# A change to a kernel

A Trainium2 kernel in Tile. Each change is traced through the code before it is run; then its result is given, and at the end why.

## The inputs

The reference program's inputs, by name, type and shape:

~~~text
x: float32 [4, 1024, 256]
ctx_1024: float32 [4, 77, 256]
_lenS2: int32 [4]
L0_attn_ln_w: float32 [256]
L0_attn_ln_b: float32 [256]
L0_attn_Wq: float32 [256, 256]
L0_attn_Wk: float32 [256, 256]
L0_attn_Wv: float32 [256, 512]
L0_attn_conv_q: float32 [256, 4]
L0_attn_conv_k: float32 [256, 4]
L0_attn_conv_v: float32 [512, 4]
L0_attn_Wb: float32 [256, 4]
L0_attn_Wa: float32 [256, 4]
L0_attn_A_log: float32 [4]
L0_attn_dt_bias: float32 [4]
L0_attn_Wg: float32 [256, 512]
L0_attn_norm_w: float32 [128]
L0_attn_Wo: float32 [512, 256]
L0_xattn_Wq: float32 [256, 1024]
L0_xattn_Wk: float32 [256, 1024]
L0_xattn_Wv: float32 [256, 1024]
L0_xattn_Wo: float32 [1024, 256]
L0_xattn_q_norm_w: float32 [64]
L0_xattn_k_norm_w: float32 [64]
L0_ffn_router_w: float32 [8, 256]
L0_ffn_gate_w: float32 [8, 256, 512]
L0_ffn_gate_b: float32 [8, 512]
L0_ffn_up_w: float32 [8, 256, 512]
L0_ffn_up_b: float32 [8, 512]
L0_ffn_down_w: float32 [8, 512, 256]
L0_ffn_down_b: float32 [8, 256]
~~~

## The kernel

This version passes the check below. Parts that the changes do not touch are left out, as marked.

~~~python
from contextlib import ExitStack
from itertools import chain
import numpy as np
import concourse.bass as bass
import concourse.tile as tile
from concourse import mybir
from concourse._compat import with_exitstack
F32 = mybir.dt.float32
I32 = mybir.dt.int32
AF = mybir.ActivationFunctionType
ALU = mybir.AluOpType
AX = mybir.AxisListType
PSUM = bass.MemoryType.PSUM
P = 128
B, T, D = 4, 1024, 256
NS = T // P
KC = D // P
H, HK, HV = 4, 64, 128
DV = H * HV
NCH = (2 * D + DV) // P
NQK = 2 * D // P
KCONV = 4
HALO = KCONV - 1
XH, XD, SC = 16, 64, 77
XC = XH * XD // P
NE, FF = 8, 512
FC = FF // P
EPS = 1e-5
Q = 32
NQ = P // Q
NT = (2 * B * T + NE * (P - 1)) // P
STRIDE = B * T + P
NROW = NE * STRIDE + NE * P
EW = 2 * KC * FF + FC * D
B_G, B_U, B_D = 0, NE * FF, 2 * NE * FF
C_LNW, C_LNB = 0, KC
C_CONV = 2 * KC
C_XQ = C_CONV + NCH * KCONV
C_XK = C_XQ + 1
C_GB = C_XK + 1
C_UB = C_GB + NE * FC
NCOLS = C_UB + NE * FC
R_ALOG, R_DT, R_NW = 0, H, 2 * H
NROWS = 2 * H + HV
K_ID, K_LE, K_GT, K_NGE, K_ONE = range(5)
NSQ = 5
N_POS, N_PART, N_HEAD = 0, SC, SC + 1
N_LT = N_HEAD + 2
N_FREE = N_LT + NE * NE
N_STEP = N_FREE + NE
N_UNIT = N_STEP + max(NT, B * T // P)
NNARROW = N_UNIT + Q * Q // 2
# ... lines 53 to 74 left out
def kernel_body(ctx: ExitStack, tc: tile.TileContext, a: dict, out: bass.AP):
    nc = tc.nc
    mm = nc.tensor.matmul
    def bc(ap, shape):
        return ap.to_broadcast(shape)
    const = ctx.enter_context(tc.tile_pool(name="const", bufs=1))
    ps_pool = ctx.enter_context(tc.tile_pool(name="ps", bufs=8, space=PSUM))
    def bank(name):
        return ps_pool.tile([P, 512], F32, tag="bank", name=name)
    sq = const.tile([P, NSQ, P], F32, name="sq")
    nc.sync.dma_start(out=sq, in_=a["consts"])
    nw = const.tile([P, N_UNIT], F32, name="nw")
    nc.sync.dma_start(out=nw, in_=a["narrow"][:, 0:N_UNIT])
    cols = const.tile([P, NCOLS], F32, name="cols")
    nc.sync.dma_start(out=cols, in_=a["cols"])
    rows = const.tile([P, NROWS], F32, name="rows")
    nc.sync.dma_start(out=rows, in_=a["rows"])
    ident, le, gt, nge, ones = (sq[:, n, :] for n in (K_ID, K_LE, K_GT, K_NGE, K_ONE))
    rw = const.tile([P, KC, NE], F32, name="rw")
    nc.scalar.dma_start(out=rw, in_=a["rwT"].rearrange("(c p) e -> p c e", p=P))
    nhalf = const.tile([P, XH], F32, name="nhalf")
    nc.gpsimd.memset(nhalf, -0.5)
    phalf = const.tile([P, B], F32, name="phalf")
    nc.gpsimd.memset(phalf, 0.5)
    xg = tc.dram_tile([NROW, D], F32, name="xg")
    yg = tc.dram_tile([NT * P, D], F32, name="yg")
    bd = tc.dram_tile([2 * NE * FC, P], F32, name="bd")
    pbr = bank("pbr")
    nc.tensor.transpose(pbr[0 : 2 * NE * FC, 0:P], cols[:, C_GB:NCOLS], ident)
    br = const.tile([2 * NE * FC, P], F32, name="br")
    nc.vector.tensor_copy(br, pbr[0 : 2 * NE * FC, 0:P])
    nc.sync.dma_start(out=bd, in_=br)
    zero = const.tile([P, 1, D], F32, name="zero")
    nc.gpsimd.memset(zero, 0.0)
# ... lines 109 to 114 left out
    def tokens(i, src=None):
        if src is None:
            return xd[i * B * P : (i + 1) * B * P, :].rearrange("(b p) d -> p b d", b=B)
        return src[:, i * P : (i + 1) * P, :].rearrange("b p d -> p b d")
    def rsqrt(pool, src, n, eps, scale, name):
        r = pool.tile([P, n], F32, tag=name, name=name, bufs=4)
        nc.vector.tensor_scalar(r, src, scale, eps, ALU.mult, ALU.add)
        nc.gpsimd.tensor_tensor(r, r, nhalf[:, :n], ALU.pow)
        return r
    def layernorm(pool, dst, src, name):
        st = pool.tile([P, 6], F32, tag=f"st{name}", name=f"st{name}", bufs=4)
        mv = pool.tile([P, 2], F32, tag=f"mv{name}", name=f"mv{name}", bufs=4)
        nc.vector.bn_stats(st, src)
        nc.vector.bn_aggr(mv, st)
        r = rsqrt(pool, mv[:, 1:2], 1, EPS, 1.0, f"rs{name}")
        nc.vector.tensor_scalar(dst, src, mv[:, 0:1], r, ALU.subtract, ALU.mult)
    def interleave(*gens):
        gens = list(gens)
        while gens:
            for g in list(gens):
                if next(g, gens) is gens:
                    gens.remove(g)
    scan_scope, proj_scope = ExitStack(), ExitStack()
    wp = scan_scope.enter_context(tc.tile_pool(name="dw", bufs=1))
    wk = scan_scope.enter_context(tc.tile_pool(name="dwk", bufs=2))
    slab = scan_scope.enter_context(tc.tile_pool(name="dslab", bufs=3))
    pj = proj_scope.enter_context(tc.tile_pool(name="pj", bufs=1, side="right"))
    wqkv = pj.tile([P, KC, NCH * P], F32, name="wqkv")
    wba = pj.tile([P, KC, 2 * H], F32, name="wba")
# ... lines 144 to 150 left out
    wg = wp.tile([P, KC, DV], F32, name="wg")
    nc.scalar.dma_start(out=wg, in_=a["L0_attn_Wg"].rearrange("(c p) n -> p c n", p=P))
    wo = wp.tile([P, H, D], F32, name="wo")
# ... lines 154 to 156 left out
    nwc = wp.tile([P, 1], F32, name="nwc")
# ... lines 158 to 161 left out
    nega = pj.tile([P, H], F32, name="nega")
# ... lines 163 to 165 left out
    for b in range(B):
        s = wp.tile([P, 2, 2 * HV], F32, tag=f"state{b}", name=f"state{b}")
        nc.gpsimd.memset(s, 0.0)
        state.append(s)
    before = []
    def convolve(dst, c, nT):
        w0 = C_CONV + c * KCONV
        for j in range(2):
# ... lines 174 to 184 left out
            ch = dst[:, 2 * j : 2 * j + 2, :]
            nc.scalar.activation(ch, pre[:, :, 0:P], AF.Identity, scale=cols[:, w0 : w0 + 1])
            for n in range(1, KCONV):
                nc.vector.scalar_tensor_tensor(
# ... lines 189 to 191 left out
    def project(i, made):
        made["x"] = xi = slab.tile([P, B, D], F32, tag="xi", name="xi", bufs=3)
        nc.sync.dma_start(out=xi, in_=tokens(i, a["x"]))
        nT = slab.tile([P, KC, B, HALO + P], F32, tag="nT", name="nT")
        if i:
# ... lines 197 to 201 left out
        for b in range(B):
            n = pj.tile([P, D], F32, tag="nrm", name="nrm", bufs=4)
            layernorm(slab, n, xi[:, b, :], "a")
            nrm.append(n)
        for c in range(KC):
# ... lines 207 to 232 left out
        def small(name):
            return slab.tile([P, B, H], F32, tag=name, name=name)
        beta, za, u, s, s2, p, g = (small(n) for n in ("beta", "za", "u", "s", "s2", "p", "g"))
        nc.scalar.activation(beta, pba[:, :, 0:H], AF.Exp, scale=-1.0)
        nc.vector.tensor_tensor(
            za,
# ... lines 239 to 242 left out
        nc.vector.tensor_scalar_add(beta, beta, 1.0)
        nc.vector.reciprocal(beta, beta)
        nc.vector.scalar_tensor_tensor(u, za, -1.0, za, ALU.mult, ALU.max)
        nc.scalar.activation(u, u, AF.Exp, scale=-1.0)
        nc.vector.tensor_scalar_add(s, u, 2.0)
        nc.vector.reciprocal(s, s)
        nc.vector.tensor_tensor(s, s, u, ALU.mult)
        nc.vector.tensor_tensor(s2, s, s, ALU.mult)
# ... lines 251 to 268 left out
        ex = slab.tile([P, 3, B, H], F32, tag="ex", name="ex")
        nc.scalar.activation(ex.rearrange("p n b h -> p (n b h)"), pd[:, 0 : 3 * B * H], AF.Exp)
        el = slab.tile([P, B, 2], F32, tag="el", name="el")
# ... lines 272 to 275 left out
        qw = slab.tile([P, B, 2, H], F32, tag="qw", name="qw")
        nc.vector.tensor_copy(qw[:, :, 0, :], ex[:, 0])
        nc.vector.tensor_scalar_mul(qw[:, :, 1, :], ex[:, 0], -1.0)
        kq = [slab.tile([P, 2, B, P], F32, tag=f"kq{r}", name="kq", bufs=3) for r in range(2)]
        pss = bank("pss")
        for r in range(2):
            for n in range(2):
                yield from convolve(kq[r][:, n], (1 - n) * 2 + r, nT)
                sqr = wk.tile([P, B, P], F32, tag="sqr", name="sqr", bufs=3)
# ... lines 285 to 297 left out
        both = pss[:, 0 : 2 * B * H].rearrange("p (n b h) -> p n b h", n=2, b=B)
        nc.vector.tensor_scalar(eq, both[:, 1], 1e-6, EPS * HV * HK, ALU.add, ALU.mult)
        nc.vector.tensor_scalar_add(ik, both[:, 0], 1e-6)
        nc.vector.reciprocal(rk, ik)
        nc.gpsimd.tensor_tensor(ik, ik, bc(phalf.unsqueeze(2), [P, B, H]), ALU.pow)
        nc.vector.scalar_tensor_tensor(nb, beta, -1.0, rk, ALU.mult, ALU.mult)
        nc.vector.scalar_tensor_tensor(cd, ex[:, 1], -1.0, nb, ALU.mult, ALU.mult)
        made.update(nT=nT, kq=kq, g=g, nb=nb, cd=cd, ik=ik, eq=eq, el=el, qw=qw)
    def values(made):
        made["v"] = v = [slab.tile([P, B, P], F32, tag=f"v{c}", name="v", bufs=2) for c in range(H)]
        for c in range(H):
            yield from convolve(v[c], NQK + c, made["nT"])
    def work(name, shape, **kw):
        return wk.tile(shape, F32, tag=name, name=name, **kw)
# ... lines 312 to 348 left out
    def blocks(i, made):
        n = NQ * B * H
        mine = slice((i % 2) * n, (i % 2 + 1) * n)
        def diagonal(x, j):
            return x[j * Q : (j + 1) * Q, :, j * Q : (j + 1) * Q]
        def kept(x, j):
            r0 = (i % 2) * n + j * B * H
            return x[r0 : r0 + B * H, :].rearrange("h (s t) -> s h t", s=Q)
        for j in range(NQ):
            nc.sync.dma_start(out=kept(ab, j), in_=diagonal(made["bp"][:, 0], j))
        am = slab.tile([P, Q, Q], F32, tag="am", name="am", bufs=1)
        for half in range(2):
            nc.sync.dma_start(
                out=am[half * n : (half + 1) * n].rearrange("p s t -> p (s t)"), in_=ab[mine, :]
            )
        ut = slab.tile([P, Q // 2, Q], F32, tag="ut", name="ut", bufs=1)
        pr = slab.tile([P, Q // 2, Q], F32, tag="pr", name="pr", bufs=1)
        nc.sync.dma_start(out=ut.rearrange("p r t -> p (r t)"), in_=a["narrow"][:, N_UNIT:])
        for k in range(Q - 1):
            r, w = k // 2 + 1, Q - 1 - k
# ... lines 369 to 377 left out
        for half in range(2):
            nc.sync.dma_start(
                out=ub[mine, :].rearrange("p (r q t) -> q p r t", q=2, t=Q)[half],
                in_=ut[half * n : (half + 1) * n],
            )
        for j in range(NQ):
            nc.sync.dma_start(out=diagonal(made["tt"], j), in_=kept(ub, j))
    def invert(b, made):
        bp, tt = made["bp"][:, 0, b * H : (b + 1) * H], made["tt"][:, b * H : (b + 1) * H]
# ... lines 387 to 437 left out
    def scan(i, b, made):
# ... lines 439 to 457 left out
        for h in range(H):
            nc.scalar.activation(
                kd[:, h], pt[:, (H + h) * HK : (H + h + 1) * HK], AF.Identity,
                scale=made["cd"][:, b, h : h + 1],
            )
            nc.scalar.activation(
                vt[:, h], pv[:, h * HV : (h + 1) * HV], AF.Identity,
                scale=made["ik"][:, b, h : h + 1],
            )
        pqd = bank("pqd")
# ... lines 468 to 488 left out
        py = bank("py")
# ... lines 490 to 546 left out
        so = slab.tile([P, H], F32, tag="so", name="so", bufs=4)
# ... lines 548 to 577 left out
        nc.vector.scalar_tensor_tensor(x1, made["x"][:, b, :], 2.0, px[:, 0:D], ALU.mult, ALU.add)
        layernorm(slab, x1, x1, "b")
        nc.sync.dma_start(out=tokens(i)[:, b, :], in_=x1)
    made = [{} for _ in range(NS)]
    tts = []
    for j in range(2):
        tt = wp.tile([P, B * H, P], F32, tag=f"tt{j}", name=f"tt{j}")
        nc.gpsimd.memset(tt, 0.0)
        tts.append(tt)
    def prepared(i):
        made[i]["bp"] = slab.tile([P, 2, B * H, P], F32, tag="bp", name="bp", bufs=2)
        made[i]["tt"] = tts[i % 2]
        gens = [prepare(i, b, made[i]) for b in range(B)]
        interleave(*(chain(*gens[n::2]) for n in range(2)))
        blocks(i, made[i])
    def inverted(i):
        gens = [invert(b, made[i]) for b in range(B)]
        interleave(*(chain(*gens[n::2]) for n in range(2)))
    def scans(i):
        return [
            chain(scan(i, b, made[i]), scan(i, b + 1, made[i])) for b in range(0, B, 2)
        ]
# ... lines 600 to 603 left out
    for i in range(NS - 1):
        prepared(i + 1)
        ahead = [project(i + 2, made[i + 2])] if i + 2 < NS else []
        interleave(*scans(i), chain(values(made[i + 1]), *ahead))
        inverted(i + 1)
    proj_scope.close()
    xw_scope, xkv_scope = ExitStack(), ExitStack()
    xkv = xkv_scope.enter_context(tc.tile_pool(name="xkv", bufs=1, side="right"))
    xwk = xkv.tile([P, KC, XH * XD], F32, name="xwk")
    xwv = xkv.tile([P, KC, XH * XD], F32, name="xwv")
    def xload(w, n):
        nc.sync.dma_start(out=w, in_=a[f"L0_xattn_{n}"].rearrange("(c p) n -> p c n", p=P))
    xload(xwk, "Wk")
    xload(xwv, "Wv")
    interleave(*scans(NS - 1))
    scan_scope.close()
    keep = ctx.enter_context(tc.tile_pool(name="keep", bufs=1))
    xw = xw_scope.enter_context(tc.tile_pool(name="xw", bufs=1))
    xwq = xw.tile([P, KC, XH * XD], F32, name="xwq")
    xwo = xw.tile([P, XC, D], F32, name="xwo")
    xload(xwq, "Wq")
    xload(xwo, "Wo")
    xs = []
    for i in range(NS):
        xt = keep.tile([P, B, D], F32, tag=f"xs{i}", name=f"xs{i}")
        nc.sync.dma_start(out=xt, in_=tokens(i))
        xs.append(xt)
    x_scope = ExitStack()
    xk = x_scope.enter_context(tc.tile_pool(name="xk", bufs=1))
    xp = x_scope.enter_context(tc.tile_pool(name="xp", bufs=2))
    kbd = xk.tile([P, XC, B, 2 * SC], F32, name="kbd")
    nc.gpsimd.memset(kbd, 0.0)
    vs = xk.tile([SC, B, XH * XD], F32, name="vs")
    ctx_scope = ExitStack()
    cp = ctx_scope.enter_context(tc.tile_pool(name="cp", bufs=2))
    cx = cp.tile([SC, B, D], F32, name="cx", bufs=1)
    nc.sync.dma_start(out=cx, in_=a["ctx_1024"].rearrange("b s d -> s b d"))
    leni = cp.tile([P, B], I32, name="leni", bufs=1)
    nc.sync.dma_start(out=leni, in_=a["lens"])
    lens = xk.tile([P, B], F32, name="lens")
    nc.vector.tensor_copy(lens, leni)
    alive = xk.tile([SC, B], F32, name="alive")
    nc.vector.tensor_scalar(alive, lens[:SC], nw[:SC, N_PART : N_PART + 1], None, ALU.is_gt)
    bias = xk.tile([P, B, SC], F32, name="bias")
    for b in range(B):
        nc.vector.tensor_scalar(
            bias[:, b, :], nw[:, N_POS : N_POS + SC], lens[:, b : b + 1], -1e9, ALU.is_ge, ALU.mult
        )
    wqk = xk.tile([P, 1], F32, name="wqk")
    nc.vector.tensor_tensor(wqk, cols[:, C_XQ : C_XQ + 1], cols[:, C_XK : C_XK + 1], ALU.mult)
    cT = cp.tile([P, KC, B * SC], F32, name="cT", bufs=1)
# ... lines 655 to 661 left out
    def context(b):
        def projected(w, j):
            ps = bank("pkv")
            for kc in range(KC):
                mm(
                    ps[:SC, :],
                    lhsT=cT[:, kc, b * SC : (b + 1) * SC],
                    rhs=w[:, kc, j * 512 : (j + 1) * 512],
                    start=kc == 0,
                    stop=kc == KC - 1,
                )
            return ps[:SC, :]
# ... lines 674 to 677 left out
        for j in range(2):
# ... lines 679 to 681 left out
            ksq = cp.tile([SC, XH // 2, XD], F32, tag="ksq", name="ksq")
            nc.scalar.activation(ksq, pk3, AF.Square)
            ks = cp.tile([SC, XH // 2], F32, tag="ks", name="ks")
            nc.vector.tensor_reduce(ks, ksq, AX.X, ALU.add)
            kr = cp.tile([SC, XH // 2], F32, tag="kr", name="kr")
            nc.vector.tensor_scalar(kr, ks, 1.0 / XD, EPS, ALU.mult, ALU.add)
            nc.gpsimd.tensor_tensor(kr, kr, nhalf[:SC, : XH // 2], ALU.pow)
            nc.gpsimd.tensor_scalar_mul(kr, kr, alive[:, b : b + 1])
            kn = cp.tile([SC, XH // 2, XD], F32, tag="kn", name="kn", bufs=4)
# ... lines 691 to 710 left out
    xq = x_scope.enter_context(tc.tile_pool(name="xq", bufs=2))
    def queries(i, t):
        xT = xp.tile([P, KC, B * P], F32, tag="xT", name="xT", bufs=1)
        for c in range(KC):
            pt = bank("pxt")
            for b in range(B):
                nc.tensor.transpose(
                    pt[:, b * P : (b + 1) * P], xs[i][:, b, c * P : (c + 1) * P], ident
                )
            yield
            nc.scalar.copy(xT[:, c, :], pt)
        t["qT"] = qT = xq.tile([P, XC, B * P], F32, tag="qT", name="qT")
        pss = bank("pss")
        for c in range(XC):
# ... lines 725 to 735 left out
            qsq = xp.tile([P, B * P], F32, tag="qsq", name="qsq")
# ... lines 737 to 746 left out
        ss = xp.tile([P, B, XH], F32, tag="qss", name="qss")
        nc.vector.tensor_copy(ss.rearrange("p b h -> p (b h)"), pss[:, 0 : B * XH])
        t["ss"] = ss
    def attend(i, b, t):
        rq = rsqrt(xp, t["ss"][:, b, :], XH, XD * EPS, 1.0, "rq")
        sc = xq.tile([P, XH, SC], F32, tag="sc", name="sc", bufs=4)
        for c0, n in ((0, 3), (3, 3), (6, 2)):
# ... lines 754 to 768 left out
            )
        nc.gpsimd.tensor_tensor(sc, sc, bc(bias[:, b : b + 1, :], [P, XH, SC]), ALU.add)
        yield
        top = xp.tile([P, XH], F32, tag="top", name="top", bufs=4)
# ... lines 773 to 776 left out
        den = xp.tile([P, XH], F32, tag="den", name="den", bufs=4)
        nc.vector.tensor_reduce(den, sc, AX.X, ALU.add)
        nc.vector.reciprocal(den, den)
        nc.gpsimd.tensor_tensor(sc, sc, bc(den.unsqueeze(2), [P, XH, SC]), ALU.mult)
        yield
        oT = xp.tile([P, XC, P], F32, tag="oT", name="oT", bufs=4)
        for g in range(4):
# ... lines 784 to 787 left out
            aT = xp.tile([SC, 4, P], F32, tag="aT", name="aT", bufs=3)
# ... lines 789 to 808 left out
        x2 = xp.tile([P, D], F32, tag="x2", name="x2")
        nc.vector.tensor_tensor(x2, xs[i][:, b, :], px[:, 0:D], ALU.add)
        layernorm(xp, xs[i][:, b, :], x2, "c")
    t = [{} for _ in range(NS)]
    interleave(queries(0, t[0]))
    for i in range(NS):
        ahead = [queries(i + 1, t[i + 1])] if i + 1 < NS else []
        interleave(*ahead, *(attend(i, b, t[i]) for b in range(B)))
    x_scope.close()
    xw_scope.close()
    ek = ctx.enter_context(tc.tile_pool(name="ek", bufs=1))
    r_scope = ExitStack()
    rp = r_scope.enter_context(tc.tile_pool(name="rp", bufs=1, side="right"))
    wall = ek.tile([P, NE * EW], F32, name="wall")
    for e in range(NE):
        for off, n, w in ((0, "gate_w", FF), (KC * FF, "up_w", FF), (2 * KC * FF, "down_w", D)):
            k = KC if w == FF else FC
            nc.sync.dma_start(
                out=wall[:, e * EW + off : e * EW + off + k * w].rearrange("p (c n) -> p c n", n=w),
                in_=a[f"L0_ffn_{n}"][e].rearrange("(c p) n -> p c n", p=P),
            )
    ball = ek.tile([P, B_D + NE * D], F32, name="ball")
    nc.scalar.dma_start(out=ball[:, 0:B_D].rearrange("p (n c) -> p n c", c=P), in_=bc(bd.rearrange("(o n) c -> o n c", o=1), [P, 2 * NE * FC, P]))
    nc.scalar.dma_start(out=ball[:, B_D:], in_=bc(a["L0_ffn_down_b"].rearrange("(o e) d -> o (e d)", o=1), [P, NE * D]))
    def tiles():
        def t(name, shape, dt=F32):
            return rp.tile(shape, dt, name=name)
        full = t("full", [P, NE, T * B // P])
        nt, upto = t("nt", [P, NE]), t("upto", [P, NE])
        steps = nw[:, N_STEP : N_STEP + T * B // P].unsqueeze(1)
        count = t("count", [P, NE])
        nc.vector.tensor_tensor(count, free, nw[:, N_FREE : N_FREE + NE], ALU.subtract)
        nc.vector.tensor_tensor(
            full, bc(count.unsqueeze(2), [P, NE, T * B // P]), bc(steps, [P, NE, T * B // P]), ALU.is_gt
        )
        nc.vector.tensor_reduce(nt, full, AX.X, ALU.add)
        sq8 = t("sq8", [P, NE, NE])
        lt = nw[:, N_LT : N_LT + NE * NE].rearrange("p (e j) -> p e j", e=NE)
        nc.vector.tensor_tensor(sq8, bc(nt.unsqueeze(1), [P, NE, NE]), lt, ALU.mult)
        nc.vector.tensor_reduce(upto, sq8, AX.X, ALU.add)
        nc.vector.tensor_tensor(upto, upto, nt, ALU.add)
        past = t("past", [P, NT, NE])
        number = bc(nw[:, N_STEP : N_STEP + NT].unsqueeze(2), [P, NT, NE])
        nc.vector.scalar_tensor_tensor(
            past, number, 1.0 / P, bc(upto.unsqueeze(1), [P, NT, NE]), ALU.mult, ALU.is_ge
        )
        ex_, row = t("tex", [P, NT]), t("trow", [P, NT])
        nc.vector.tensor_reduce(ex_, past, AX.X, ALU.add)
        nc.vector.tensor_tensor(past, past, bc(nt.unsqueeze(1), [P, NT, NE]), ALU.mult)
        nc.vector.tensor_reduce(row, past, AX.X, ALU.add)
        nc.vector.scalar_tensor_tensor(
            row, row, -1.0 * P, nw[:, N_STEP : N_STEP + NT], ALU.mult, ALU.add
        )
        nc.vector.scalar_tensor_tensor(row, ex_, 1.0 * STRIDE, row, ALU.mult, ALU.add)
        nc.vector.tensor_scalar_min(ex_, ex_, NE - 1.0)
        ei, ri = (ek.tile([P, NT], I32, name=n) for n in ("ei", "ri"))
        nc.vector.tensor_copy(ei, ex_)
        nc.vector.tensor_copy(ri, row)
        n = NS * B * 2
        flat = at.rearrange("p i b k -> p (i b k)")
        gap = t("gap", [P, n, NE])
        behind = nw[:, N_FREE : N_FREE + NE]
        nc.vector.tensor_scalar(nt, nt, 1.0 * P, -1.0 * STRIDE, ALU.mult, ALU.add)
        nc.vector.scalar_tensor_tensor(
            gap, bc(flat.unsqueeze(2), [P, n, NE]), -1.0 * STRIDE, bc(behind.unsqueeze(1), [P, n, NE]), ALU.add, ALU.is_gt
        )
        nc.vector.tensor_tensor(gap, gap, bc(nt.unsqueeze(1), [P, n, NE]), ALU.mult)
        moved = t("moved", [P, n])
        nc.vector.tensor_reduce(moved, gap, AX.X, ALU.add)
        nc.vector.tensor_tensor(flat, flat, moved, ALU.add)
        nc.vector.tensor_copy(found, at)
        return ei, ri
    slots, found = (ek.tile([P, NS, B, 2], I32, name=n) for n in ("slots", "found"))
    at = ek.tile([P, NS, B, 2], F32, name="at")
    share = ek.tile([P, NS, B, 2], F32, name="share")
    free = ek.tile([P, NE], F32, name="free")
    nc.vector.tensor_copy(free, nw[:, N_FREE : N_FREE + NE])
    def route(i):
        xT = rp.tile([P, KC, B * P], F32, tag="xT", name="xT3")
        for c in range(KC):
            pt = bank("pet")
            for b in range(B):
                nc.tensor.transpose(
                    pt[:, b * P : (b + 1) * P], xs[i][:, b, c * P : (c + 1) * P], ident
                )
            nc.scalar.copy(xT[:, c, :], pt)
        pr = bank("pr")
        lg = pr[:, 0 : B * NE].rearrange("p (b e) -> p b e", b=B)
        for b in range(B):
            for c in range(KC):
                mm(
                    lg[:, b, :],
                    lhsT=xT[:, c, b * P : (b + 1) * P],
                    rhs=rw[:, c, :],
                    start=c == 0,
                    stop=c == KC - 1,
                )
        pw = rp.tile([P, B, NE], F32, tag="pw", name="pw")
        red = rp.tile([P, B], F32, tag="red", name="red")
        def over(x):
            return bc(x.unsqueeze(2), [P, B, NE])
        nc.vector.tensor_reduce(red, lg, AX.X, ALU.max)
        nc.vector.tensor_tensor(pw, lg, over(red), ALU.subtract)
        nc.scalar.activation(pw, pw, AF.Exp)
        nc.vector.tensor_reduce(red, pw, AX.X, ALU.add)
        nc.vector.reciprocal(red, red)
        nc.vector.tensor_tensor(pw, pw, over(red), ALU.mult)
        big, same = (rp.tile([P, B, NE, NE], F32, tag=n, name=n) for n in ("big", "same"))
        pj_, pe_ = bc(pw.unsqueeze(2), [P, B, NE, NE]), bc(pw.unsqueeze(3), [P, B, NE, NE])
        lt = nw[:, N_LT : N_LT + NE * NE].rearrange("p (o e j) -> p o e j", o=1, e=NE)
        nc.vector.tensor_tensor(big, pj_, pe_, ALU.is_gt)
        nc.vector.tensor_tensor(same, pj_, pe_, ALU.is_equal)
        nc.vector.tensor_tensor(same, same, bc(lt, [P, B, NE, NE]), ALU.mult)
        nc.vector.tensor_tensor(big, big, same, ALU.add)
        rank = rp.tile([P, B, NE], F32, tag="rank", name="rank")
        nc.vector.tensor_reduce(rank, big, AX.X, ALU.add)
        sel = rp.tile([P, 3, B, NE], F32, tag="sel", name="sel")
        for k in range(2):
            nc.vector.tensor_scalar(sel[:, k], rank, float(k), None, ALU.is_equal)
        nc.vector.tensor_tensor(sel[:, 2], sel[:, 0], sel[:, 1], ALU.add)
        got = rp.tile([P, B, 2, NE], F32, tag="got", name="got")
        pair = sel[:, 0:2].rearrange("p k b e -> p b k e")
        nc.vector.tensor_tensor(got, pair, bc(pw.unsqueeze(2), [P, B, 2, NE]), ALU.mult)
        nc.vector.tensor_reduce(share[:, i], got, AX.X, ALU.add)
        nc.vector.tensor_reduce(red, share[:, i], AX.X, ALU.add)
        nc.vector.tensor_scalar_add(red, red, 1e-9)
        nc.vector.reciprocal(red, red)
        nc.vector.tensor_tensor(share[:, i], share[:, i], bc(red.unsqueeze(2), [P, B, 2]), ALU.mult)
        pc = bank("pcount")
        both = sel[:, 2].rearrange("p b e -> p (b e)")
        n = B * NE
        mm(pc[:, 0:n], lhsT=le, rhs=both, start=True, stop=False)
        for b in range(B - 1):
            for j in range(b + 1, B):
                mm(
                    pc[:, j * NE : (j + 1) * NE],
                    lhsT=ones,
                    rhs=sel[:, 2, b, :],
                    start=False,
                    stop=b == B - 2,
                )
        pn = bank("pn")
        for b in range(B):
            mm(pn[:, 0:NE], lhsT=ones, rhs=sel[:, 2, b, :], start=b == 0, stop=b == B - 1)
        place = rp.tile([P, B, NE], F32, tag="place", name="place")
        nc.vector.tensor_tensor(
            place,
            pc[:, 0:n].rearrange("p (b e) -> p b e", b=B),
            bc(free.unsqueeze(1), [P, B, NE]),
            ALU.add,
        )
        nc.vector.tensor_tensor(free, free, pn[:, 0:NE], ALU.add)
        nc.vector.tensor_tensor(got, pair, bc(place.unsqueeze(2), [P, B, 2, NE]), ALU.mult)
        nc.vector.tensor_reduce(at[:, i], got, AX.X, ALU.add)
        nc.vector.tensor_copy(slots[:, i], at[:, i])
        for b in range(B):
            for k in range(2):
                ins = nc.gpsimd.indirect_dma_start(
                    out=xg,
                    out_offset=bass.IndirectOffsetOnAxis(ap=slots[:, i, b, k : k + 1], axis=0),
                    in_=xs[i][:, b, :],
                    in_offset=None,
                )
                apart(ins, "scatter")
    def apart(ins, group):
        ins = getattr(ins, "ins", ins)
        tc.declare_no_dep(ins, group=group, reason="rows of its own")
        tc.add_to_no_dep_group(group, ins)
    for i in range(NS):
        route(i)
    ei, ri = tiles()
    behind = ek.tile([P, NE], I32, name="behind")
    nc.vector.tensor_scalar_add(free, free, 1.0)
    nc.vector.tensor_copy(behind, free)
    for e in range(NE):
        row = nc.values_load(
            behind[0:1, e : e + 1], engines=(mybir.EngineType.SP,), min_val=0, max_val=NROW - P,
            skip_runtime_bounds_check_because="within the expert's rows and the tile behind them",
        )
        apart(nc.sync.dma_start(out=xg[bass.ds(row, P), :], in_=zero[:, 0, :]), "scatter")
    r_scope.close()
    ep = ctx.enter_context(tc.tile_pool(name="ep", bufs=2))
    SP, PE, DVE = (mybir.EngineType.SP, mybir.EngineType.PE, mybir.EngineType.DVE)
    st = [{} for _ in range(NT)]
    def fetch(j):
        t = st[j]
        t["row"] = nc.values_load(
            ri[0:1, j : j + 1], engines=(SP,), min_val=0, max_val=NROW - P,
            skip_runtime_bounds_check_because="a row of its table",
        )
        t["x"] = ep.tile([P, D], F32, tag="mx", name="mx", bufs=4)
        nc.sync.dma_start(out=t["x"], in_=xg[bass.ds(t["row"], P), :])
    def turned(j):
        t = st[j]
        pt = bank("pmx")
        for c in range(KC):
            nc.tensor.transpose(pt[:, c * P : (c + 1) * P], t["x"][:, c * P : (c + 1) * P], ident)
        t["xT"] = ep.tile([P, KC, P], F32, tag="mxT", name="mxT", bufs=3)
        nc.scalar.copy(t["xT"].rearrange("p c n -> p (c n)"), pt[:, 0 : KC * P])
    def hidden(j):
        t = st[j]
        e = t["e"] = nc.values_load(
            ei[0:1, j : j + 1], engines=(PE, DVE), min_val=0, max_val=NE - 1,
            skip_runtime_bounds_check_because="an expert",
        )
        pg, pu = bank("pgt"), bank("pup")
        for ps, off in ((pg, 0), (pu, KC * FF)):
            for c in range(KC):
                mm(
                    ps,
                    lhsT=t["xT"][:, c, :],
                    rhs=wall[:, bass.ds(e * EW + off + c * FF, FF)],
                    start=c == 0,
                    stop=c == KC - 1,
                )
        sg = ep.tile([P, FF], F32, tag="sg", name="sge", bufs=2)
        nc.vector.tensor_tensor(sg, pg, ball[:, bass.ds(e * FF + B_G, FF)], ALU.add)
        nc.scalar.activation(sg, sg, AF.Silu)
        nc.vector.tensor_tensor(pu, pu, ball[:, bass.ds(e * FF + B_U, FF)], ALU.add)
        t["h"] = ep.tile([P, FF], F32, tag="mh", name="mh", bufs=2)
        nc.vector.tensor_tensor(t["h"], pu, sg, ALU.mult)
    def turn_h(j):
        t = st[j]
        pt = bank("pmh")
        for f in range(FC):
            nc.tensor.transpose(pt[:, f * P : (f + 1) * P], t["h"][:, f * P : (f + 1) * P], ident)
        t["hT"] = ep.tile([P, FC, P], F32, tag="mhT", name="mhT", bufs=2)
        nc.scalar.copy(t["hT"].rearrange("p c n -> p (c n)"), pt)
    def down(j):
        t = st[j]
        e = t["e"]
        px = bank("pdn")
        for f in range(FC):
            mm(
                px[:, 0:D],
                lhsT=t["hT"][:, f, :],
                rhs=wall[:, bass.ds(e * EW + 2 * KC * FF + f * D, D)],
                start=f == 0,
                stop=f == FC - 1,
            )
        y = ep.tile([P, D], F32, tag="my", name="my", bufs=3)
        nc.vector.tensor_tensor(y, px[:, 0:D], ball[:, bass.ds(e * D + B_D, D)], ALU.add)
        nc.sync.dma_start(out=yg[j * P : (j + 1) * P, :], in_=y)
    for j in range(-3, NT + 2):
        for step, ahead in ((fetch, 3), (hidden, 0), (turn_h, -1), (turned, 1), (down, -1)):
            if 0 <= j + ahead < NT:
                step(j + ahead)
    def combine(i):
        for b in range(B):
            x = xs[i][:, b, :]
            for k in range(2):
                g = ep.tile([P, D], F32, tag="part", name="part", bufs=4)
                nc.gpsimd.indirect_dma_start(
                    out=g,
                    out_offset=None,
                    in_=yg,
                    in_offset=bass.IndirectOffsetOnAxis(ap=found[:, i, b, k : k + 1], axis=0),
                )
                nc.vector.scalar_tensor_tensor(
                    x, g, share[:, i, b, k : k + 1], x, ALU.mult, ALU.add
                )
            layernorm(ep, x, x, "d")
        nc.sync.dma_start(out=out[:, i * P : (i + 1) * P, :].rearrange("b p d -> p b d"), in_=xs[i])
    for i in range(NS):
        combine(i)
_WHOLE = [
    "x",
    "ctx_1024",
    "L0_attn_Wq",
    "L0_attn_Wk",
    "L0_attn_Wv",
    "L0_attn_Wg",
    "L0_attn_Wo",
    "L0_xattn_Wq",
    "L0_xattn_Wk",
    "L0_xattn_Wv",
    "L0_xattn_Wo",
    "L0_ffn_gate_w",
    "L0_ffn_up_w",
    "L0_ffn_down_w",
    "L0_ffn_down_b",
]
def _laid_out(inputs):
    g = {k: np.asarray(v) for k, v in inputs.items()}
    def columns(v, n):
        return np.asarray(v).reshape(n, P).T
    conv = np.concatenate([g[f"L0_attn_conv_{n}"] for n in "qkv"], axis=0)
    cols = np.concatenate(
        [
            columns(g["L0_attn_ln_w"], KC),
            columns(g["L0_attn_ln_b"], KC),
            conv.reshape(NCH, P, KCONV).transpose(1, 0, 2).reshape(P, NCH * KCONV),
            np.tile(g["L0_xattn_q_norm_w"], P // XD).reshape(P, 1),
            np.tile(g["L0_xattn_k_norm_w"], P // XD).reshape(P, 1),
            columns(g["L0_ffn_gate_b"], NE * FC),
            columns(g["L0_ffn_up_b"], NE * FC),
        ],
        axis=1,
    )
    row = np.concatenate([g["L0_attn_A_log"], g["L0_attn_dt_bias"], g["L0_attn_norm_w"]])
    arrays = {k: g[k] for k in _WHOLE}
    arrays["cols"] = cols
    arrays["rows"] = np.tile(row[None, :], (P, 1))
    arrays["lens"] = np.tile(g["_lenS2"][None, :], (P, 1))
    arrays["wba"] = np.concatenate([g["L0_attn_Wb"], g["L0_attn_Wa"]], axis=1)
    arrays["rwT"] = g["L0_ffn_router_w"].T
    arrays["consts"], arrays["narrow"] = _consts()
    return {f"in_{k}": np.ascontiguousarray(v) for k, v in arrays.items()}
def kernel(**inputs):
    import concourse.bacc as _bacc
    from concourse.bass_utils import run_bass_kernel_spmd as _run
    nc = _bacc.Bacc("TRN2", target_bir_lowering=False, num_devices=1)
    arrays = _laid_out(inputs)
    args = {
        k[3:]: nc.dram_tensor(k, v.shape, mybir.dt.from_np(v.dtype), kind="ExternalInput").ap()
        for k, v in arrays.items()
    }
    out = nc.dram_tensor("out_0", (B, T, D), F32, kind="ExternalOutput").ap()
    with tile.TileContext(nc) as tc:
        kernel_body(tc, args, out)
    r = _run(nc, [arrays], core_ids=[0])
    return r.results[0]["out_0"]
~~~

## The check

Each version is built for the chip and then run in the instruction-level simulator with its race detector on. The run must end, and the outputs must be finite and agree with the reference within bounds. A version can fail by a data race, a semaphore race, a deadlock, NaN or inf, wrong values, a read of memory that it has not written, or a refusal by the build. The simulator fills memory that was never written with NaN and refuses most reads of bytes that still belong to an earlier tile. Tile gives a tile its slot at its first write; tiles of one tag take their slots in the order in which the code first writes them, while other ready work may be reordered; a deadlock over slots is found when the kernel is built. The race detector takes semaphore waits and drains, with what follows from them, as order. Queue order serves between TensorE's matmuls and transposes, except in the row-tile case below; on another engine it does not order a compute instruction's write after an earlier compute instruction's read, whatever the distance. It also counts as data races, when nothing orders them, two engines on one PSUM bank and 32-partition quadrant, reads included; two matmuls from different row tiles of one tiling mode into one bank and quadrant; and two Pool instructions in which different Q7 cores both read or both write the same 16 partitions, the cores being counted from each operand's start partition. A wait on an engine's compute instruction covers its earlier compute instructions. Most reads of SBUF or PSUM bytes last written under another tensor's name are refused, padding included.

## Change 1, to the kernel above

~~~diff
--- before.py
+++ after.py
@@ -1032,7 +1032,7 @@
         pt = bank("pmh")
         for f in range(FC):
             nc.tensor.transpose(pt[:, f * P : (f + 1) * P], t["h"][:, f * P : (f + 1) * P], ident)
-        t["hT"] = ep.tile([P, FC, P], F32, tag="mhT", name="mhT", bufs=2)
+        t["hT"] = ep.tile([P, FC, P], F32, tag="mhT", name="mhT", bufs=3)
         nc.scalar.copy(t["hT"].rearrange("p c n -> p (c n)"), pt)
     def down(j):
         t = st[j]
@@ -1049,15 +1049,19 @@
         y = ep.tile([P, D], F32, tag="my", name="my", bufs=3)
         nc.vector.tensor_tensor(y, px[:, 0:D], ball[:, bass.ds(e * D + B_D, D)], ALU.add)
         nc.sync.dma_start(out=yg[j * P : (j + 1) * P, :], in_=y)
-    for j in range(-3, NT + 2):
-        for step, ahead in ((fetch, 3), (hidden, 0), (turn_h, -1), (turned, 1), (down, -1)):
+    for j in range(-3, NT + 3):
+        for step, ahead in ((fetch, 3), (hidden, 0), (turn_h, -1), (turned, 1), (down, -2)):
             if 0 <= j + ahead < NT:
                 step(j + ahead)
+    eps = ek.tile([P, 1], F32, name="eps")
+    nc.vector.memset(eps, EPS)
     def combine(i):
+        x4 = xs[i]
+        mv = ep.tile([P, B, 2], F32, tag="mv", name="mv")
         for b in range(B):
-            x = xs[i][:, b, :]
+            x = x4[:, b, :]
             for k in range(2):
-                g = ep.tile([P, D], F32, tag="part", name="part", bufs=4)
+                g = ep.tile([P, D], F32, tag="part", name="part", bufs=6)
                 nc.gpsimd.indirect_dma_start(
                     out=g,
                     out_offset=None,
@@ -1067,8 +1071,18 @@
                 nc.vector.scalar_tensor_tensor(
                     x, g, share[:, i, b, k : k + 1], x, ALU.mult, ALU.add
                 )
-            layernorm(ep, x, x, "d")
-        nc.sync.dma_start(out=out[:, i * P : (i + 1) * P, :].rearrange("b p d -> p b d"), in_=xs[i])
+            st = ep.tile([P, 6], F32, tag="st", name="st", bufs=4)
+            nc.vector.bn_stats(st, x)
+            nc.vector.bn_aggr(mv[:, b], st)
+        r, nm = (ep.tile([P, B], F32, tag=n, name=n) for n in ("r", "nm"))
+        nc.scalar.activation(r, mv[:, :, 1], AF.Sqrt, bias=eps)
+        nc.vector.reciprocal(r, r)
+        nc.vector.scalar_tensor_tensor(nm, mv[:, :, 0], -1.0, r, ALU.mult, ALU.mult)
+        for b in range(B):
+            nc.scalar.activation(
+                x4[:, b, :], x4[:, b, :], AF.Identity, scale=r[:, b : b + 1], bias=nm[:, b : b + 1]
+            )
+        nc.sync.dma_start(out=out[:, i * P : (i + 1) * P, :].rearrange("b p d -> p b d"), in_=x4)
     for i in range(NS):
         combine(i)
 _WHOLE = [
~~~

### Trace

1. The diff, hunk by hunk.
 - Tag `mhT` goes from `bufs=2` to 3.
 - The expert loop ends at `NT + 3`, and `down` runs with ahead -2 instead of -1. This touches `t["hT"]`, `t["e"]`, bank `pdn`, `my` and `yg`.
 - New tile `eps` [P,1] in `ek`, filled by a vector memset.
 - `combine` takes alias `x4` and new `mv` [P,B,2], and `part` goes from 4 to 6 buffers.
 - `layernorm(ep, x, x, "d")` goes. In its place come `st` [P,6], `bn_stats`, `bn_aggr` into `mv[:, b]`, a ScalarE `Sqrt`, `reciprocal`, `nm`, four `Identity` activations into `x4`, and the output DMA from `x4`.

2. Trip counts. NT = (2·4·1024 + 8·127)/128 = 9208/128 = 71 (floor).
 - j = -3 runs only fetch(0).
 - j = 0 runs fetch(3), hidden(0), turned(1). turned(0) ran at j = -1.
 - j = 1 runs fetch(4), hidden(1), turn_h(0), turned(2).
 - j = 2 runs fetch(5), hidden(2), turn_h(1), turned(3), down(0).
 - j = 40 runs fetch(43), hidden(40), turn_h(39), turned(41), down(38).
 - j = 71 runs turn_h(70), down(69); j = 72 runs down(70); j = 73 does nothing.
 All 71 blocks of `yg` are still written once.

3. Can a slot order lock up? hT(j) is first written in trip j+1 and last read in trip j+2, after turn_h(j+1) has been written. Two are live and three slots exist, so turn_h(3) takes hT(0)'s slot after down(0) in trip 2. `mh`: h(0) is written in trip 0 and read by turn_h(0) in trip 1; h(2) needs that slot in trip 2. That closes. `mxT` and `mx` keep their distances.

4. PSUM banks. One trip first-writes pgt, pup, pmh, pmx, pdn: five of eight slots of tag `bank`. Each is evacuated inside its own step: pgt and pup by the vector adds and multiply, pmh and pmx by `nc.scalar.copy`, pdn by the bias add. pdn(j-2) needs hT(j-2), produced a trip earlier, so no bank waits for a later bank. Two live tiles hold different banks, so no two engines meet in one through this change.

5. Does the expert register survive the longer wait? `e = t["e"]` is loaded for PE and DVE in hidden(j) and used in down(j) two trips on. Each load returns a new value in `st[j]`, so three are live where two were. No hand-written register is overwritten. Register capacity is not stated by the Trainium skill, but one more live value per engine is a small growth.

6. Space in `ep` time, in bytes per partition, rounded up to 32.
 - const: sq 2560, nw 896, cols 416, rows 544, rw 64, nhalf 64, phalf 32, br 512, zero 1024 = 6112.
 - keep: 8·4096 = 32768.
 - ek: wall 98304, ball 40960, slots/found/at/share 1024, free 32, ei and ri 576, behind 32, eps 32 = 140960.
 - ep: mx 4096, mxT 3072, sg 4096, mh 4096, mhT 6144, my 3072, part 6144, mv 64, st 128, r and nm 128 = 31040.
 - Sum: 6112 + 32768 + 140960 + 31040 = 210880.
 The Trainium skill's SBUF page gives 224 KiB less 16 KiB of descriptor scratch, about 208 KiB = 212992. That leaves 2112. `rp` is closed before `ep` opens. Lines 109 to 114 are left out and could hold another const tile; what the later text needs from there includes `xd`, `ab` and `ub`, all DMA endpoints, so nothing printed points at a large SBUF tile. The sum fits, closely.

7. Can `ek` give out `eps` with `ep` already open above it? `wp.tile(... tt{j})` is called after `wk` and `slab` were entered, the same pattern. The name `eps` is not taken in `ek`. `rsqrt` has its own parameter `eps`, so nothing is shadowed.

8. Does `st` inside `combine` break the list `st`? It is local to `combine`. fetch, hidden and down close over the outer `st`, and combine never reads the outer one. Tag `st` is new in `ep`.

9. Are all bytes read written first, under their own name? `mv[:, b]` is written for b = 0..3, two columns each, so all 8 columns exist before `mv[:, :, 1]` and `mv[:, :, 0]` are read. `eps` is filled over all 128 partitions. `r` is written by Sqrt before reciprocal, and `nm` before Identity. `xs[i]` is whole from earlier.

10. Operands. `bias=eps` is [P,1] fp32 in SBUF. The Sqrt input has step 2 in the free dim, shape [P,4], matching `r`. `scale=r[:, b : b + 1]` and `bias=nm[:, b : b + 1]` are per-partition pointers, which ACTIVATE takes. bn_stats over 256 elements gives 6 values, as in `layernorm`. The two-input vector op for nm starts both inputs at partition 0. All legal.

11. Values. r = 1/sqrt(var + 1e-5), formerly (var·1.0 + 1e-5)^-0.5. nm = -mean·r, and x·r + nm = (x - mean)·r. Same mathematics. The skill's ScalarE page warns of a loose Sqrt budget but measures at most 58 ULP over [1,2), roughly 7e-6 relative. The argument is positive, so no NaN. Needed table loads are placed by the build; Identity is among every set's cheap fillers.

12. Ordering. combine(0): gather into `g`, DVE accumulates into x, bn_stats reads x, ACT later overwrites x in place, the DMA reads all of x4. Each edge crosses tracked tile accesses. Sqrt of combine(2) on ACT rewrites the `r` slot that combine(0)'s Identities read on ACT. Queue order would not serve here. But a tile release depends on all accessors, and the clock Tile keeps covers the engine itself; `red` and `got` in `route`, one slot each and all DVE, rest on the same mechanism. The write carries its dependency.

13. `part` with six slots: combine(0) fills slots 0 to 5, then the seventh gather waits for the DVE read of slot 0. Gathers read `yg` only after all 71 block stores, which the tracked DRAM tile orders. Moving down(70) one trip later stays before combine(0) in code.

14. Weighing. Slots, banks, trips, values and operands close. The riskiest new access is the ACT rewrite of `r` and of `x4` in place, closed by the tracked release and read edges. What remains is the 2112-byte space margin with six lines unseen, and the extra live register. The forecast is a pass.

Verdict before the run: it passes the check (chance of passing: 86 in 100).

### Result

The version passed the check. It also gave the right result on a Trainium2 chip.

## Why change 1 passed

A near version was refused by the build:

~~~text
ValueError: Not enough space for pool "ep" with 32.3125 kb per partition, max_allocated=0 in MemoryType.SB. There was 32.21875 kb per partition left
  Pool allocated at kernel.py:990
  line 1142, in kernel: kernel_body(tc, args, out)
~~~

From that version to this one:

~~~diff
--- before.py
+++ after.py
@@ -1062,5 +1062,5 @@
             x = x4[:, b, :]
             for k in range(2):
-                g = ep.tile([P, D], F32, tag="part", name="part", bufs=8)
+                g = ep.tile([P, D], F32, tag="part", name="part", bufs=6)
                 nc.gpsimd.indirect_dma_start(
                     out=g,
~~~

The tight place for this change is SBUF space for pool `ep`. It opens beside `const`, `keep` and `ek`, and `ek` alone holds `wall` at 98304 bytes and `ball` at 40960 per partition.

The line that keeps it right is `g = ep.tile([P, D], F32, tag="part", name="part", bufs=6)`. Each slot is 256 fp32, 1024 bytes. The near version's eight slots gave 32.3125 KiB, or 33088 bytes, against 32.21875 KiB, or 32992 bytes, left: 96 too many. Two slots fewer give 31040 bytes, leaving 1952. The rest of `ep` adds up to match: `mx` 4096, `mxT` 3072, `sg` 4096, `mh` 4096, `mhT` 6144, `my` 3072, `part` 6144, and `mv`, `st`, `r`, `nm` together 320.

The deciding rule, that a pool must fit in what its neighbours leave, comes from the message; the sizes come from the code. The third `mhT` slot also draws 2048 bytes from this space. Seven slots of `part` would by the same sum fit (not run).

The delayed `down` and the ScalarE normalisation keep their meaning: all 71 blocks are stored, and `x * r + nm` equals the old `(x - mean) * r`.

The trace in hindsight. The forecast was right. Step 6 decided it: its `ep` total of 31040 bytes is exactly the near version's 33088 less two 1024-byte slots. Its false words are "That leaves 2112": the message shows 32992 bytes available, so 1952 are left. Step 14 repeats the wrong figure in "the 2112-byte space margin". Its printed tiles outside `ep` do total 179840; the missing 160 bytes are not explained by the printed lines. Its remark on lines 109 to 114 was a guess. The pass settles the doubts over the space margin, the allocation of `eps` after `ep` opened, and the third live expert value of step 5.

To carry over. When a change raises `bufs` in a pool that shares SBUF with large resident tiles, add up the pool in bytes for every tag and compare it with what the other open pools leave, keeping a margin for tiles declared in unseen lines.
